# A change to a kernel

A Trainium2 kernel in Tile for eight cores. Each change is traced through the code before it is run; then its result is given, and at the end why.

## The reference

~~~python
import numpy as np
import jax
import jax.numpy as jnp
def _softmax(x, axis=-1):
    return jax.nn.softmax(x, axis=axis)
def _gelu(x):
    return jax.nn.gelu(x, approximate=True)
def _silu(x):
    return jax.nn.silu(x)
def _sigmoid(x):
    return jax.nn.sigmoid(x)
def _layernorm(x, axis=-1, eps=1e-5):
    m = jnp.mean(x, axis=axis, keepdims=True)
    v = jnp.var(x, axis=axis, keepdims=True)
    return (x - m) / jnp.sqrt(v + eps)
def _scatter_add(tgt, idx, src, axis=0):
    return tgt.at[idx].add(src)
def _segment_sum(src, seg, n):
    return jax.ops.segment_sum(src, seg, n)
kernel_name = 'mk_conv_preact_d1_conv_nchw256_988218'
def setup_float32(seed: int = 0):
    np.random.seed(seed)
    _w = jnp.asarray
    def _rec_inputs():
        import jax
        import jax.numpy as jnp
        _gk = jax.random.key(0)
        x = -0.000125 + 0.9999 * jax.random.normal(jax.random.fold_in(_gk, 1), (8, 256, 128, 128), jnp.float32)
        return x
    x = _rec_inputs()
    def _L0_conv_setup():
        import jax, jax.numpy as jnp
        import numpy as np
        B, C, H, W = (8, 256, 128, 128)
        HEADS = 16
        HEADC = C // HEADS
        EPS = 1e-05
        def _layernorm(x, w, b):
            mean = jnp.mean(x, axis=-1, keepdims=True)
            std = jnp.std(x, axis=-1, keepdims=True, ddof=1)
            return (x - mean) / (std + EPS) * w + b
        key = jax.random.key(0)
        k1, k2 = jax.random.split(key)
        x = jax.random.normal(k1, (B, C, H, W), dtype=jnp.float32)
        w_qkv = jax.random.normal(k2, (3 * C, C), dtype=jnp.float32) * (1.0 / np.sqrt(C))
        b_qkv = jnp.zeros((3 * C,), dtype=jnp.float32)
        kln_w = jnp.ones((HEADS, HEADC), dtype=jnp.float32)
        kln_b = jnp.zeros((HEADS, HEADC), dtype=jnp.float32)
        vln_w = jnp.ones((HEADS, HEADC), dtype=jnp.float32)
        vln_b = jnp.zeros((HEADS, HEADC), dtype=jnp.float32)
        return {'x': x, 'w_qkv': w_qkv, 'b_qkv': b_qkv, 'kln_w': kln_w, 'kln_b': kln_b, 'vln_w': vln_w, 'vln_b': vln_b}
    _L0_conv_all = _L0_conv_setup()
    _L0_conv_in = {k: v for k, v in _L0_conv_all.items() if k in ('w_qkv', 'b_qkv', 'kln_w', 'kln_b', 'vln_w', 'vln_b', )}
    del _L0_conv_all
    return {
        "x": x,
        "L0_conv_w_qkv": _L0_conv_in["w_qkv"],
        "L0_conv_b_qkv": _L0_conv_in["b_qkv"],
        "L0_conv_kln_w": _L0_conv_in["kln_w"],
        "L0_conv_kln_b": _L0_conv_in["kln_b"],
        "L0_conv_vln_w": _L0_conv_in["vln_w"],
        "L0_conv_vln_b": _L0_conv_in["vln_b"],
    }
def reference_float32(x, L0_conv_w_qkv, L0_conv_b_qkv, L0_conv_kln_w, L0_conv_kln_b, L0_conv_vln_w, L0_conv_vln_b):
    import jax
    import jax.numpy as jnp
    def _L0_conv_ref(x, w_qkv, b_qkv, kln_w, kln_b, vln_w, vln_b):
        import jax, jax.numpy as jnp
        import numpy as np
        B, C, H, W = (8, 256, 128, 128)
        HEADS = 16
        HEADC = C // HEADS
        EPS = 1e-05
        def _layernorm(x, w, b):
            mean = jnp.mean(x, axis=-1, keepdims=True)
            std = jnp.std(x, axis=-1, keepdims=True, ddof=1)
            return (x - mean) / (std + EPS) * w + b
        b, c, h, w = x.shape
        n = h * w
        qkv = jnp.einsum('bchw,oc->bhwo', x, w_qkv) + b_qkv
        qkv = qkv.reshape(b, n, HEADS, -1)
        q, k, v = jnp.split(qkv, 3, axis=-1)
        k = _layernorm(k, kln_w, kln_b)
        v = _layernorm(v, vln_w, vln_b)
        kv = jnp.einsum('bnhd,bnhe->bhde', k, v) / n
        out = jnp.einsum('bnhd,bhde->bnhe', q, kv)
        out = out.reshape(b, h, w, c).transpose(0, 3, 1, 2)
        return out
    def _gn(v, G=32, eps=1e-5):
        B_, C_, H_, W_ = v.shape
        g = v.reshape(B_, G, C_ // G, H_, W_)
        m = jnp.mean(g, axis=(2, 3, 4), keepdims=True)
        s = jnp.var(g, axis=(2, 3, 4), keepdims=True)
        return ((g - m) / jnp.sqrt(s + eps)).reshape(v.shape)
    def _ln_c(v, eps=1e-6):
        m = jnp.mean(v, axis=1, keepdims=True)
        s = jnp.var(v, axis=1, keepdims=True)
        return (v - m) / jnp.sqrt(s + eps)
    def _ln_t(v, eps=1e-5):
        m = jnp.mean(v, axis=-1, keepdims=True)
        s = jnp.var(v, axis=-1, keepdims=True)
        return (v - m) / jnp.sqrt(s + eps)
    def _to_tokens(v):
        B_, C_, H_, W_ = v.shape
        return v.reshape(B_, C_, H_ * W_).transpose(0, 2, 1)
    def _from_tokens(t, like):
        B_, C_, H_, W_ = like.shape
        return t.transpose(0, 2, 1).reshape(B_, C_, H_, W_)
    x = x + _L0_conv_ref(_gn(x), L0_conv_w_qkv, L0_conv_b_qkv, L0_conv_kln_w, L0_conv_kln_b, L0_conv_vln_w, L0_conv_vln_b)
    return x
_drawn_inputs = setup_float32
def setup_float32(seed=0):
    import zlib
    import numpy as np
    out = dict(_drawn_inputs(seed))
    spreads = {'L0_conv_b_qkv': (0.0, 0.1),
     'L0_conv_kln_w': (1.0, 0.2),
     'L0_conv_kln_b': (0.0, 0.1),
     'L0_conv_vln_w': (1.0, 0.2),
     'L0_conv_vln_b': (0.0, 0.1)}
    factors = {}
    for name, (base, spread) in spreads.items():
        noise = np.random.default_rng([zlib.crc32(name.encode()), seed]).standard_normal(out[name].shape)
        drawn = base * np.exp(spread * noise) if base else spread * noise
        out[name] = jnp.asarray(drawn.astype(out[name].dtype))
    for name, factor in factors.items():
        out[name] = (out[name] * factor).astype(out[name].dtype)
    return out
def setup_inputs():
    return {k: jnp.asarray(v).astype(jnp.bfloat16) for k, v in setup_float32(0).items()}
def reference(**inputs):
    out = reference_float32(**{k: v.astype(jnp.float32) for k, v in inputs.items()})
    return jax.tree.map(lambda v: v.astype(jnp.bfloat16), out)
~~~

## The kernel

This version passes the check below. Parts that the changes do not touch are left out, as marked.

~~~python
import ml_dtypes
import numpy as np
import concourse.bass as bass
from concourse import libnrt, mybir
from concourse.libnrt import get_dma_mask_from_physical
BF = mybir.dt.bfloat16
F32 = mybir.dt.float32
AF = mybir.ActivationFunctionType
ALU = mybir.AluOpType
AX = mybir.AxisListType
ET = mybir.EngineType
B, C, HW = 8, 256, 16384
NCORE = 8
TOK = HW // NCORE
HEADS, D = 16, 16
NS = 8
CT = 512
FREE_INC = 2
NX = 4
NG = 4
GN_EPS, LN_EPS = 1e-5, 1e-5
def input_shard_spec():
    return {"x": (None, None, ("core_a", "core_b", "hbm"), None)}
def _constants():
# ... lines 25 to 28 left out
    rm = np.zeros((16, 16), np.float32)
    rm[:15, :15] = np.eye(15)
    rm[15, :15] = -1
    b = {}
    for side, base in (("k", 16), ("v", 32), ("q", 0)):
        m = np.zeros((3, 128, 128), np.float32)
        for row in range(384):
            h, w = row // 48, row % 48 - base
            if 0 <= w < 16:
                for d in range(16):
                    center = 0.0 if side == "q" else 1 / 16
                    m[row // 128, row % 128, d * 8 + h] = (d == w) - center
        b["P" + side] = m.transpose(1, 0, 2).reshape(128, 384)
# ... lines 42 to 47 stand in the diff
    b["esel"] = esel
    b["eselT"] = np.tile(esel.T, (8, 1))
    par = np.zeros((128, 2, 128), np.float32)
    for a in range(2):
# ... lines 52 to 58 stand in the diff
    hsame = (ho_h[:, None] == dh_h[None, :]).astype(np.float32)
    f["rmnat"] = hsame * rm[ho_o][:, dh_d]
    f["e15nat"] = hsame * (dh_d[None, :] == 15)
    f["ident32"] = np.eye(128, dtype=np.float32)
    def pack(t):
        at, off = {}, 0
        for n, v in t.items():
            at[n] = (off, off + v.shape[1])
            off += v.shape[1]
        return at, np.concatenate(list(t.values()), axis=1)
    return pack(b), pack(f)
class Task:
    def __init__(self, eng, dur, fn, deps=(), pri=0.0, ring=None, frees=None, other=None):
        self.eng, self.dur, self.fn, self.pri, self.ring = eng, dur, fn, pri, ring
        self.other = other
        self.deps = [(d, None) if isinstance(d, Task) else d for d in deps if d is not None]
        self.users, self.left, self.start, self.end = [], 0, None, None
        self.takers = []
# ... lines 77 to 84 left out
def plan(tasks):
# ... lines 86 to 113 left out
    while len(order) < len(tasks):
        best = None
        for e, ts in avail.items():
# ... lines 117 to 120 left out
            first = min(at for at, _ in can)
# ... lines 122 to 153 left out
def kernel(tc, ins, outs):
# ... lines 155 to 158 left out
    V, A, T, G, S = nc.vector, nc.scalar, nc.tensor, nc.gpsimd, nc.sync
    (bat, btab), (fat, ftab) = _constants()
    bdram = nc.inline_tensor(btab.astype(ml_dtypes.bfloat16), name="ctab_b")
    fdram = nc.inline_tensor(ftab.astype(np.float32), name="ctab_f")
    with (
        tc.sbuf_pool(name="main", bufs=1) as mp,
        tc.sbuf_pool(name="work", bufs=2) as wp,
        tc.psum_pool(name="kvps", bufs=2) as kvpp,
        tc.psum_pool(name="gps", bufs=1) as gpp,
        tc.psum_pool(name="ops", bufs=3) as opp,
    ):
        xt = [mp.tile([128, 2, TOK], BF, name=f"x{b}") for b in range(B)]
        xn = [mp.tile([128, 2, TOK], BF, name=f"xn{i}") for i in range(NX)]
        NY = 3
# ... lines 173 to 179 stand in the diff
        WT = mp.tile([128, 2, 512], BF, name="WT")
        Wq2 = mp.tile([128, 2, 256], BF, name="Wq2")
        bq2 = mp.tile([128, 2], BF, name="bq2")
        BvT = mp.tile([128, 2, 128], BF, name="BvT")
        biasm = mp.tile([128, 512], BF, name="biasm")
        lnw = mp.tile([16, 4, 16], BF, name="lnw")
        bnat = mp.tile([16, 48], BF, name="bnat")
        vnat = mp.tile([128, 2, 2], BF, name="vnat")
        bcol = mp.tile([128, 6], BF, name="bcol")
        tok = mp.tile([16, 1], F32, name="tok")
        gneps = mp.tile([128, 1], F32, name="gneps")
        act0 = mp.tile([128, 1], F32, name="act0")
        def sync_dep(one, other):
            tc.add_manual_dep(
                one.ins,
                other.ins.name,
                mybir.DependencyInfo(mybir.DependencyClass.Sync, mybir.DependencyReason.DATA),
                reason="bounds the transfers in flight",
            )
        cb = lambda n: ctb[:, bat[n][0] : bat[n][1]]
        cf = lambda n: ctf[:, fat[n][0] : fat[n][1]]
        pid = S.partition_id()
        xsrc = [x_in[b].rearrange("(a p) h w -> p a (h w)", p=128) for b in range(B)]
        for a in range(2):
# ... lines 204 to 213 stand in the diff
            G.dma_start(out=bcol[:], in_=b_in[:].rearrange("(t p) -> p t", p=128))
            for i, n in enumerate(("kln_w", "kln_b")):
                G.dma_start(out=lnw[:, i, :], in_=ins["L0_conv_" + n][:, :])
            G.dma_start(out=bnat[:], in_=b_in[:].rearrange("(h w) -> h w", w=48))
            for i, n in enumerate(("vln_w", "vln_b")):
                G.dma_start(
# ... lines 220 to 232 stand in the diff
            return opp.tile(shape, dt, name=name, tag="o")
        tasks = []
        def task(*a, **k):
# ... lines 236 to 242 stand in the diff
        scratch = xn[2][:].rearrange("p a t -> p (a t)").bitcast(F32)
        def setup_tasks():
            def proj_w(ct):
                def pe():
                    ps = live["psw", ct] = small([128, 2, 2, 128], "psw")
                    for si, side in enumerate("kv"):
                        for a in range(2):
                            for rt in range(3):
                                T.matmul(
                                    ps[:, si, a, :],
                                    lhsT=wnat[:, a * 3 + rt, ct * 128 : (ct + 1) * 128],
                                    rhs=cb("P" + side)[:, rt * 128 : (rt + 1) * 128],
                                    start=rt == 0,
                                    stop=rt == 2,
                                )
                def act():
                    A.activation(
# ... lines 260 to 271 stand in the diff
                    for a in range(2):
                        at = si * 256 + a * 128
                        for rt in range(3):
                            T.matmul(
                                ps[:, at : at + 128],
                                lhsT=bcol[:, a * 3 + rt : a * 3 + rt + 1],
                                rhs=cb("P" + side)[:, rt * 128 : (rt + 1) * 128],
                                start=rt == 0,
                                stop=rt == 2,
# ... lines 281 to 299 stand in the diff
            o = a * 1024
            uv = scratch[:, o : o + 514].rearrange("p (i c) -> p i c", i=2)
            wq = scratch[:, o + 520 : o + 777]
            xv = scratch[:, o + 784 : o + 912]
            pm = wp.tile([128, 3, 16], F32, name="pm")
            pc = wp.tile([128, 3], F32, name="pc")
            vf = wp.tile([128, 2], F32, name="vf")
            xw = wp.tile([128, 128], F32, name="xw")
            sel = cb("parsel")[0:16, a * 128 : (a + 1) * 128]
            def par_pe():
                ps = live["par", a] = small([128, 48], "pspar")
                T.matmul(
                    ps[:, 0:32], lhsT=sel, rhs=lnw[:, 0:2, :].rearrange("p i d -> p (i d)"), start=True, stop=True
# ... lines 313 to 323 left out
            def value_rows():
# ... lines 325 to 328 left out
            def q_pe():
                ps = live["wq", a] = small([128, 256], "pswq")
# ... lines 331 to 340 left out
            def q_scale():
                G.tensor_scalar(out=wq[:, 256:257], in0=pc[:, 2:3], scalar1=1 / HW, scalar2=None, op0=ALU.mult)
                for i in range(2):
                    G.tensor_scalar(out=uv[:, i, :], in0=wq, scalar1=pc[:, i : i + 1], scalar2=None, op0=ALU.mult)
            def v_pe():
                ps = live["bv", a] = small([128, 128], "psbv")
                T.matmul(ps[:], lhsT=xv, rhs=cf("ident32"), start=True, stop=True)
            def v_copy():
                A.activation(out=BvT[:, a, :], in_=live["bv", a][:], func=AF.Copy)
            def u_pe():
                ps = live["wq2", a] = small([128, 257], "pswq2")
                T.matmul(ps[:], lhsT=cf("rc"), rhs=uv[:, 0, :], start=True, stop=False)
                T.matmul(ps[:], lhsT=cf("rb"), rhs=uv[:, 1, :], start=False, stop=True)
# ... lines 354 to 438 stand in the diff
                A.activation(out=m2[:], in_=m2[:], func=AF.Sqrt, bias=gneps[:])
            def inv():
                nonlocal sb
                sb = wp.tile([128, 2, 2], F32, name="stb")
# ... lines 443 to 464 stand in the diff
                    in_=xt[b][:, a, lo:hi],
                    func=AF.Identity,
                    bias=sb[:, a, 1:2],
                    scale=sb[:, a, 0:1],
                )
            def norm_v(a, lo, hi):
# ... lines 471 to 480 stand in the diff
                before += [projected[4 * (b - NX) + g, 1] for g in range(4)]
            elif b == 2:
                before = list(outw)
            for q in range(4):
                pri = -1400 + q if b == 0 else TAU * (4 * b + q) - 9
# ... lines 486 to 501 stand in the diff
        def kv_tasks(j):
            b, g = j // 4, j % 4
# ... lines 504 to 512 stand in the diff
                                ps[:, t, :],
                                lhsT=xn[b % NX][:, ct, at : at + 128],
                                rhs=WT[:, ct, :],
                                start=ct == 0,
# ... lines 517 to 522 stand in the diff
                    A.activation(
                        out=ysq[j][:, pr * 8 : pr * 8 + 8, :],
                        in_=live["kv", j, pr][:].rearrange("p t (s j) -> p (t s) j", j=128),
                        func=AF.Square,
                    )
                part = lambda: live["kv", j, pr][:].rearrange("p t (s j) -> p (t s) j", j=128)[:, :, 0:120]
                def copy():
                    A.activation(out=y[:, pr * 8 : pr * 8 + 8, 0:120], in_=part(), func=AF.Copy)
                def copy_v():
                    V.tensor_copy(out=y[:, pr * 8 : pr * 8 + 8, 0:120], in_=part())
                return pe, square, copy, copy_v
            sqs, cps = [], []
# ... lines 535 to 590 stand in the diff
                            lhsT=y[:, t * 4 + 2 + a, :],
                            rhs=y[:, t * 4 + a, :],
                            start=g == 0 and t == 0 and a == 0,
# ... lines 594 to 610 stand in the diff
            key = -1000 + b
            loc = {}
            def mask():
                loc["gm"] = wp.tile([128, 2, 128], BF, name="gmk")
                V.tensor_tensor(out=loc["gm"][:], in0=gtile[b][:], in1=mask2, op=ALU.mult)
            def fold():
                loc["ps"] = small([16, 256], "psge")
                T.matmul(
                    loc["ps"][:], lhsT=cb("esel"), rhs=loc["gm"][:].rearrange("p a j -> p (a j)"), start=True, stop=True
                )
            def copy():
                loc["gs"] = wp.tile([16, 256], BF, name="gs")
                A.activation(out=loc["gs"][:], in_=loc["ps"][:], func=AF.Copy)
            def send():
                r = gr[b % NG]
                inc = cc.remote_dma_broadcast_einops(
                    r[:], loc["gs"][:], remote_sem=cc.sems[8 + b], repeat="R p f -> S (R p) f"
                )
                cc.wait_inc(cc.sems[8 + b], inc, acquire=[r[:]])
            def total():
# ... lines 631 to 655 left out
            def times_b():
                loc["c"] = small([128, 2], "psc")
                for a in range(2):
                    T.matmul(
                        loc["c"][:, a : a + 1], lhsT=loc["mm"][:, a, :], rhs=bq2[:, a : a + 1], start=True, stop=True
                    )
            def a_copy():
                loc["at"] = wp.tile([128, 2, 256], BF, name="at")
                A.activation(out=loc["at"][:], in_=loc["a"][:].rearrange("p c a o -> p c (a o)"), func=AF.Copy)
            def c_copy():
                loc["co"] = wp.tile([128, 2], F32, name="co")
                V.tensor_copy(out=loc["co"][:], in_=loc["c"][:])
                amat[b] = loc
            t = masked[b] = task("V", 0.34, mask, [grams[4 * b + 3]], pri=key)
# ... lines 670 to 676 stand in the diff
            p = task("P", 0.3, times_q, [t], pri=key, ring="o")
            a = task("A", 0.5, a_copy, [p, *(o1[k] for k in range(8 * b - 16, 8 * b - 8) if k >= 0)], pri=key, frees=p)
            p = task("P", 0.05, times_b, [t], pri=key, ring="o")
            c = task("V", 0.07, c_copy, [p], pri=key, frees=p)
            chained[b] = [a, c]
        amat, sent, stored = {}, {}, {}
        def out_tasks(k):
            b, q = k // 8, k % 8
            a, s0 = q // 4, q % 4 * CT
            dst = xt[b][:, a, s0 : s0 + CT]
            loc = {}
            def pe():
                loc["ps"] = opp.tile([128, CT], F32, name="po", tag="o")
                for ct in range(2):
                    T.matmul(
                        loc["ps"][:],
                        lhsT=amat[b]["at"][:, ct, a * 128 : (a + 1) * 128],
                        rhs=xn[b % NX][:, ct, s0 : s0 + CT],
                        start=ct == 0,
                        stop=ct == 1 and k % 2 == 0,
                    )
                if k % 2:
                    T.matmul(loc["ps"][:], lhsT=cb("ident"), rhs=dst, start=False, stop=True)
# ... lines 700 to 702 left out
                    V.scalar_tensor_tensor(out=dst, in0=loc["ps"][:], scalar=co, in1=dst, op0=ALU.add, op1=ALU.add)
# ... lines 704 to 714 left out
        def send_chunk(k):
# ... lines 716 to 718 left out
            arrive = cc.sems[16 + s]
            free = cc.sems[16 + NS + s]
            src = xt[b][:, a, t * CT : (t + 1) * CT]
            dst = slot[s]
            phys = libnrt.logical_to_physical_core_id
            for arm in tc.SwitchCoreId([ET.Pool], n=128):
                r = arm.logical % 8
                root = phys(arm.logical - r)
                if r == 0:
                    masks = [get_dma_mask_from_physical(phys(arm.logical + i), root) for i in range(1, 8)]
                    if k >= NS:
                        cc.remote_sem_update_broadcast(free, release=[dst[:]])
                        cc.wait_inc(free, FREE_INC, acquire_for_writing=[tok[:]])
                    else:
                        cc.wait_entry_barrier(synchronizes=[])
                    cc.wait_inc(arrive, sum(m.bit_count() for m in masks), acquire=[dst[:]])
                else:
                    if k >= NS:
                        cc.wait_inc(free, FREE_INC, block_collective=True)
                    cc.remote_dma(
                        dst[:, r - 1, :],
                        src,
                        remote_sem=arrive,
# ... lines 742 to 752 left out
        with (
            tc.manual_schedule(engines={ET.PE, ET.Activation, ET.DVE, ET.Pool, ET.SP}),
            tc.collective(replica_groups=[list(range(8))], shared_outs=shared, sems=16 + 2 * NS) as cc,
# ... lines 756 to 769 left out
~~~

## The check

Each version is built for the chip and then run in the instruction-level simulator with its race detector on. The run must end, and the outputs must be finite and agree with the reference within bounds. A version can fail by a data race, a semaphore race, a deadlock, NaN or inf, wrong values, a read of memory that it has not written, or a refusal by the build. The simulator fills memory that was never written with NaN and refuses most reads of bytes that still belong to an earlier tile. Tile gives a tile its slot at its first write; tiles of one tag take their slots in the order in which the code first writes them, while other ready work may be reordered; a deadlock over slots is found when the kernel is built.

## Change 1, to the kernel above

~~~diff
--- before.py
+++ after.py
@@ -42,6 +42,8 @@
     ones2 = np.zeros((128, 128), np.float32)
     ones2[[0, 32]] = 1
     b["ones2"] = ones2
+    neg = np.zeros((128, 1), np.float32)
+    neg[0] = -1
     b["mask"] = same
     b["ident"] = np.eye(128, dtype=np.float32)
     esel = (dh_d[:, None] == np.arange(16)[None, :]).astype(np.float32)
@@ -52,7 +54,9 @@
         for j in range(128):
             par[8 * a + dh_h[j], a, j] = 1
     b["parsel"] = par.reshape(128, 256)
+    b["neg"] = neg
     f = {"gm": (p[:, None] // 8 == p[None, :] // 8) / (8.0 * NCORE)}
+    f["gmh"] = f["gm"] / 2
     f["dmask"] = esel
     f["rc"] = same * rm[dh_d][:, dh_d]
     f["rb"] = same * (dh_d[None, :] == 15)
@@ -173,7 +177,7 @@
         yb = [mp.tile([128, 16, 128], BF, name=f"y{i}") for i in range(NY)]
         slot = [mp.tile([128, 7, CT], BF, name=f"slot{i}") for i in range(NS)]
         gr = [mp.tile([128, 256], BF, name=f"gr{i}") for i in range(NG)]
-        gnr = [mp.tile([128, 8, 4], F32, name=f"gnr{i}") for i in range(B)]
+        gnr = [mp.tile([128, 8, 4 if i else 8], F32, name=f"gnr{i}") for i in range(B)]
         ctb = mp.tile([128, btab.shape[1]], BF, name="ctb")
         ctf = mp.tile([128, ftab.shape[1]], F32, name="ctf")
         wnat = mp.tile([128, 6, 256], BF, name="wnat")
@@ -204,10 +208,10 @@
             for h in range(2):
                 S.dma_start(out=xt[0][:, a, h * 1024 : h * 1024 + 1024], in_=xsrc[0][:, a, h * 1024 : h * 1024 + 1024])
         S.dma_start(out=wnat[:], in_=w_in[:, :].rearrange("(t p) c -> p t c", p=128))
-        for n in (slice(0, 768), slice(768, btab.shape[1])):
-            S.dma_start(out=ctb[:, n], in_=bdram[:, n])
-        A.dma_start(out=ctf[:, 0:128], in_=fdram[:, 0:128])
-        A.dma_start(out=ctf[:, 128:], in_=fdram[:, 128:])
+        S.dma_start(out=ctb[:, 0:768], in_=bdram[:, 0:768])
+        S.dma_start(out=ctf[:, 0:256], in_=fdram[:, 0:256])
+        S.dma_start(out=ctb[:, 768:], in_=bdram[:, 768:])
+        S.dma_start(out=ctf[:, 256:], in_=fdram[:, 256:])
         V.memset(gneps[:], GN_EPS)
         A.activation(out=act0[:], in_=gneps[:], func=AF.Sqrt)
         with nc.allow_non_contiguous_dma(reason="small parameter vectors"):
@@ -220,13 +224,13 @@
                     out=vnat[:, :, i],
                     in_=ins["L0_conv_" + n][:, :].rearrange("(a h) o -> (h o) a", a=2),
                 )
-        before = None
-        for b in range(1, B):
-            for a in range(2):
-                load = S.dma_start(out=xt[b][:, a, :], in_=xsrc[b][:, a, :])
-                if b > 1:
-                    sync_dep(load, before)
-                before = load
+        def load_rest(after):
+            for b in range(1, B):
+                for a in range(2):
+                    load = S.dma_start(out=xt[b][:, a, :], in_=xsrc[b][:, a, :])
+                    if after is not None:
+                        sync_dep(load, after)
+                    after = load if b > 1 or a else None
         V.memset(tok[:], 0.0)
         V.memset(biasm[:], 0.0)
         def small(shape, name, dt=F32):
@@ -236,7 +240,7 @@
             t = Task(*a, **k)
             tasks.append(t)
             return t
-        FIRST = -800
+        FIRST = -950
         TAU = 5.6
         N = 4 * B
         live = {}
@@ -260,12 +264,7 @@
                         out=WT[:, ct, :], in_=live["psw", ct][:].rearrange("p s a j -> p (s a j)"), func=AF.Copy
                     )
                 return pe, act
-            begin = task("D", 8.5, lambda: None, pri=-1e6)
-            wt = []
-            for ct in range(2):
-                pe, act = proj_w(ct)
-                t = task("P", 1.28, pe, [(begin, 0)], pri=-2600, ring="o")
-                wt.append(task("A", 0.48, act, [t], pri=-2600, frees=t))
+            begin = task("D", 7.2, lambda: None, pri=-1e6)
             def bias_pe():
                 ps = live["psb"] = small([1, 512], "psb")
                 for si, side in enumerate("kv"):
@@ -281,19 +280,30 @@
                             )
             def bias_hi():
                 A.activation(out=biasm[0:1, :], in_=live["psb"][:], func=AF.Copy)
+            def bias_rest():
+                T.matmul(live["psb"][:], lhsT=cb("neg"), rhs=biasm[:], start=False, stop=True, skip_group_check=True)
             def bias_lo():
-                V.tensor_tensor(out=biasm[32:33, :], in0=live["psb"][:], in1=biasm[0:1, :], op=ALU.subtract)
-            pb = task("P", 1.2, bias_pe, [(begin, 0)], pri=-2500, ring="o")
-            hi = task("A", 0.48, bias_hi, [pb], pri=-1900)
-            lo = task("V", 0.6, bias_lo, [hi], pri=-1450, frees=pb)
+                A.activation(out=biasm[32:33, :], in_=live["psb"][:], func=AF.Copy)
+            pb = task("P", 1.3, bias_pe, [(begin, 0)], pri=-2700, ring="o")
+            hi = task("A", 0.48, bias_hi, [pb], pri=-2700)
+            wt = []
+            for ct in range(2):
+                pe, act = proj_w(ct)
+                t = task("P", 1.28, pe, [(begin, 0)], pri=-2650 if ct == 0 else -1800, ring="o")
+                wt.append(task("A", 0.48, act, [t], pri=-2600, frees=t))
+            t = task("P", 0.43, bias_rest, [hi, wt[0]], pri=-2000)
+            lo = task("A", 0.48, bias_lo, [t], pri=-1900, frees=pb)
             def warm_pe(i):
                 def fn():
                     if i == 0:
                         live["warm"] = kvpp.tile([128, 2, 512], F32, name="kv")
                     T.matmul(live["warm"][:, i % 2, :], lhsT=cb("ones2"), rhs=WT[:, 0, :], start=True, stop=True)
                 return fn
-            for i in range(14):
-                task("P", 0.43, warm_pe(i), [wt[0]], pri=-700 + i, ring=None if i else "kv")
+            first = None
+            for i in range(4):
+                t = task("P", 0.43, warm_pe(i), [wt[0], first], pri=-1360, ring=None if i else "kv")
+                first = first or t
+            first.takers.append(t)
             return [*wt, lo, begin]
         outw = []
         def out_weight_tasks(a):
@@ -354,85 +364,141 @@
             def u_copy():
                 A.activation(out=Wq2[:, a, :], in_=live["wq2", a][:, 0:256], func=AF.Copy)
                 A.activation(out=bq2[:, a : a + 1], in_=live["wq2", a][:, 256:257], func=AF.Copy)
-            p0 = -1350 + a
-            p = task("P", 0.15, par_pe, [(begin, 2.0)], pri=p0, ring="o")
+            p0 = FIRST + 190 + (a + 0.9) * TAU
+            p = task("P", 0.15, par_pe, [(begin, 2.5)], pri=p0, ring="o")
             m = task("V", 0.12, par_mask, [p], pri=p0, frees=p)
             c = task("V", 0.12, par_sum, [m], pri=p0)
-            vr = task("L", 2.5, value_rows, [(begin, 2.0)], pri=p0)
-            qp = task("P", 0.4, q_pe, [(begin, 2.0)], pri=p0, ring="o")
+            vr = task("L", 2.5, value_rows, [(begin, 2.5)], pri=p0)
+            qp = task("P", 0.4, q_pe, [(begin, 2.5)], pri=p0, ring="o")
             qc = task("A", 0.26, q_copy, [qp], pri=p0, frees=qp)
             qs = task("L", 2.5, q_scale, [qc, c], pri=p0)
             vp = task("P", 0.4, v_pe, [vr], pri=p0, ring="o")
             vc = task("A", 0.16, v_copy, [vp], pri=p0, frees=vp)
-            p0 = FIRST + 3.4 * TAU + a
+            p0 = FIRST + 190 + 3.4 * TAU + a
             up = task("P", 1.1, u_pe, [qs], pri=p0, ring="o")
             uc = task("A", 0.35, u_copy, [up], pri=p0, frees=up)
             outw.extend((vc, uc))
         last_aggr = {}
         def load_time(b, a, q):
             if b == 0:
-                return 3.0 + 0.9 * (2 * a + q // 2)
-            return 9.0 + 2 * a if b == 1 else 16.0 + 3.5 * (2 * (b - 2) + a)
+                return 2.8 + 0.8 * (2 * a + q // 2)
+            return 12.5 + 2 * a if b == 1 else 18.0 + 3.5 * (2 * (b - 2) + a)
         xnt = {}
         o1 = {}
         projected = {}
         def gn_tasks(b):
             s6 = mv = r = g = m2 = sb = None
-            key = -1500 if b == 0 else FIRST + 2 * TAU if b == 1 else -300
+            key = -1500 if b == 0 else FIRST + 1.5 * TAU if b == 1 else -300
             pieces = []
             def stat(a, q):
                 def fn():
                     nonlocal s6, mv
                     if a == 0 and q == 0:
                         s6 = wp.tile([128, 2, 4, 6], F32, name="s6")
-                        mv = wp.tile([128, 2, 2], F32, name="mv")
+                        mv = wp.tile([128, 4, 2], F32, name="mv")
                     V.bn_stats(out=s6[:, a, q, :], in_=xt[b][:, a, q * 512 : (q + 1) * 512])
                 return fn
-            base = (FIRST + 0.5 * TAU, 1.0) if b == 1 else (TAU * (4 * b - 5), 1.4)
+            base = (FIRST + 0.3 * TAU, 1.0) if b == 1 else (TAU * (4 * b - 5), 1.4)
             prev = last_aggr.get(b - 2)
-            for i in range(8):
+            def whole(square):
+                def fn():
+                    A.activation(
+                        out=xn[3][:, int(square), 0:1024],
+                        in_=xt[0][:, 0, 1024:2048],
+                        func=AF.Square if square else AF.Copy,
+                        scale=1 / 32 if square else 1 / 1024,
+                        accum_out=mv[:, 1, int(square) : int(square) + 1],
+                    )
+                return fn
+            halves = [(a, q) for a in range(2) for q in range(4) if b or a or q < 2]
+            for i, (a, q) in enumerate(halves):
                 arrive = task("G", 0.0, lambda: None, pri=0)
                 pieces.append(
                     task(
                         "V",
                         0.6,
-                        stat(i // 4, i % 4),
-                        [(arrive, load_time(b, i // 4, i % 4)), prev, pieces[0] if pieces else None],
+                        stat(a, q),
+                        [(arrive, load_time(b, a, q)), prev, pieces[0] if pieces else None],
                         pri=-1500 if b == 0 else base[0] + base[1] * i,
                     )
                 )
-            def aggr(a):
+            sums = []
+            if b == 0:
+                for square in (False, True):
+                    arrive = task("G", 0.0, lambda: None, pri=0)
+                    sums.append(task("A", 0.95, whole(square), [(arrive, 3.6), pieces[0]], pri=-3000))
+            def aggr(u):
                 def fn():
-                    V.bn_aggr(out=mv[:, a, :], in_=s6[:, a, :, :])
+                    src = s6[:, u, :, :] if b else s6[:, u // 2, u % 2 * 2 : u % 2 * 2 + 2, :]
+                    V.bn_aggr(out=mv[:, u, :], in_=src)
                 return fn
-            def sq():
-                nonlocal e2
-                e2 = wp.tile([128, 2, 1], F32, name="e2")
-                V.tensor_tensor(out=e2[:], in0=mv[:, :, 0:1], in1=mv[:, :, 0:1], op=ALU.mult)
-            e2 = None
-            def add():
-                V.tensor_tensor(out=mv[:, :, 1:2], in0=mv[:, :, 1:2], in1=e2[:], op=ALU.add)
+            added = None
+            def sq(lo, hi):
+                def fn():
+                    live["e2", b, lo] = wp.tile([128, 2, 1], F32, name="e2")
+                    V.tensor_tensor(
+                        out=live["e2", b, lo][:, 0 : hi - lo, :],
+                        in0=mv[:, lo:hi, 0:1],
+                        in1=mv[:, lo:hi, 0:1],
+                        op=ALU.mult,
+                    )
+                return fn
+            def add(lo, hi):
+                def fn():
+                    nonlocal added
+                    added = V.tensor_tensor(
+                        out=mv[:, lo:hi, 1:2],
+                        in0=mv[:, lo:hi, 1:2],
+                        in1=live["e2", b, lo][:, 0 : hi - lo, :],
+                        op=ALU.add,
+                    )
+                return fn
             def send():
                 inc = cc.remote_dma_broadcast_einops(
-                    gnr[b][:], mv[:].rearrange("p a s -> p (a s)"), remote_sem=cc.sems[b], repeat="R p f -> S p R f"
+                    gnr[b][:],
+                    mv[:, 0 : 2 if b else 4, :].rearrange("p a s -> p (a s)"),
+                    remote_sem=cc.sems[b],
+                    repeat="R p f -> S p R f",
                 )
                 cc.wait_inc(cc.sems[b], inc, acquire=[gnr[b][:]])
+                if b == 0:
+                    load_rest(added)
             def red():
                 nonlocal r
-                r = wp.tile([128, 4], F32, name="gnred")
-                V.tensor_reduce(out=r[:], in_=gnr[b][:].rearrange("p r f -> p f r"), axis=AX.X, op=ALU.add)
+                r = wp.tile([128, 2, 2], F32, name="gnred")
+                if b:
+                    V.tensor_reduce(
+                        out=r[:].rearrange("p a s -> p (a s)"),
+                        in_=gnr[b][:].rearrange("p r f -> p f r"),
+                        axis=AX.X,
+                        op=ALU.add,
+                    )
+                else:
+                    V.tensor_reduce(
+                        out=r[:].rearrange("p a (s o) -> p a s o", o=1),
+                        in_=gnr[b][:].rearrange("p r (a u s) -> p a s r u", a=2, u=2),
+                        axis=AX.XY,
+                        op=ALU.add,
+                    )
             def mean_pe():
-                ps = live["gn", b] = small([128, 4], "psst")
-                T.matmul(ps[:], lhsT=cf("gm"), rhs=r[:], start=True, stop=True)
+                ps = live["gn", b] = small([128, 2, 2], "psst")
+                T.matmul(
+                    ps[:].rearrange("p a s -> p (a s)"),
+                    lhsT=cf("gm" if b else "gmh"),
+                    rhs=r[:].rearrange("p a s -> p (a s)"),
+                    start=True,
+                    stop=True,
+                )
             def mean():
-                nonlocal g, m2
-                g = wp.tile([128, 2, 2], F32, name="gng")
+                nonlocal g
+                g = wp.tile([128, 2, 1], F32, name="gng")
+                V.tensor_copy(out=g[:], in_=live["gn", b][:, :, 0:1])
+            def mean2():
+                nonlocal m2
                 m2 = wp.tile([128, 2, 1], F32, name="gnm2")
-                V.tensor_copy(out=g[:], in_=live["gn", b][:].rearrange("p (a s) -> p a s", s=2))
-            def mean2():
-                V.tensor_tensor(out=m2[:], in0=g[:, :, 0:1], in1=g[:, :, 0:1], op=ALU.mult)
+                V.tensor_tensor(out=m2[:], in0=g[:], in1=g[:], op=ALU.mult)
             def var():
-                V.tensor_tensor(out=m2[:], in0=g[:, :, 1:2], in1=m2[:], op=ALU.subtract)
+                V.tensor_tensor(out=m2[:], in0=live["gn", b][:, :, 1:2], in1=m2[:], op=ALU.subtract)
             def clamp():
                 V.tensor_scalar(out=m2[:], in0=m2[:], scalar1=0.0, scalar2=None, op0=ALU.max)
             def std():
@@ -443,22 +509,32 @@
                 V.reciprocal(out=sb[:, :, 0:1], in_=m2[:])
             def shift():
                 V.scalar_tensor_tensor(
-                    out=sb[:, :, 1:2], in0=g[:, :, 0:1], scalar=-1.0, in1=sb[:, :, 0:1], op0=ALU.mult, op1=ALU.mult
-                )
-            a0 = task("V", 0.1, aggr(0), pieces[:4], pri=key)
-            a1 = task("V", 0.1, aggr(1), pieces[4:], pri=key)
-            t = task("V", 0.07, sq, [a0, a1], pri=key)
-            t = task("V", 0.07, add, [t], pri=key)
+                    out=sb[:, :, 1:2], in0=g[:], scalar=-1.0, in1=sb[:, :, 0:1], op0=ALU.mult, op1=ALU.mult
+                )
+            if b == 0:
+                t = task("V", 0.1, aggr(0), pieces[:2], pri=key)
+                t = task("V", 0.07, sq(0, 1), [t], pri=key)
+                early = task("V", 0.07, add(0, 1), [t], pri=key)
+                t0 = task("V", 0.1, aggr(2), pieces[2:4], pri=key)
+                t1 = task("V", 0.1, aggr(3), pieces[4:], pri=key)
+                t = task("V", 0.07, sq(2, 4), [t0, t1], pri=key)
+                t = task("V", 0.07, add(2, 4), [t, early], pri=key)
+            else:
+                t0 = task("V", 0.1, aggr(0), pieces[:4], pri=key)
+                t1 = task("V", 0.1, aggr(1), pieces[4:], pri=key)
+                t = task("V", 0.07, sq(0, 2), [t0, t1], pri=key)
+                t = task("V", 0.07, add(0, 2), [t], pri=key)
             last_aggr[b] = t
-            t = task("L", 0.05, send, [t], pri=key)
-            t = task("V", 0.1, red, [(t, 4.0)], pri=key)
-            p = task("P", 0.05, mean_pe, [t], pri=key - 600, ring="o")
-            t = task("V", 0.07, mean, [p], pri=key, frees=p)
-            for fn in (mean2, var, clamp):
-                t = task("V", 0.07, fn, [t], pri=key)
+            t = task("L", 0.05, send, [t, *sums], pri=key - 3000)
+            t = task("V", 0.12, red, [(t, (2.0, 3.0, 3.6)[b] if b < 3 else 8.0)], pri=key)
+            p = task("P", 0.22, mean_pe, [t], pri=key - 600, ring="o")
+            t = c = task("V", 0.07, mean, [p], pri=key, frees=p)
+            t = task("V", 0.07, mean2, [t], pri=key)
+            t = task("V", 0.07, var, [t], pri=key, frees=p)
+            t = task("V", 0.07, clamp, [t], pri=key)
             t = task("A", 0.19, std, [t], pri=key)
             t = task("V", 0.08, inv, [t], pri=key)
-            t = task("V", 0.07, shift, [t], pri=key)
+            shifted = task("V", 0.07, shift, [t], pri=key if b else -1390)
             def norm_a(a, lo, hi):
                 A.activation(
                     out=xn[b % NX][:, a, lo:hi],
@@ -471,10 +547,10 @@
                 V.tensor_scalar(
                     out=xn[b % NX][:, a, lo:hi],
                     in0=xt[b][:, a, lo:hi],
-                    scalar1=sb[:, a, 0:1],
-                    scalar2=sb[:, a, 1:2],
-                    op0=ALU.mult,
-                    op1=ALU.add,
+                    scalar1=g[:, a, :],
+                    scalar2=sb[:, a, 0:1],
+                    op0=ALU.subtract,
+                    op1=ALU.mult,
                 )
             before = [o1[k] for k in range(8 * (b - NX), 8 * (b - NX) + 8)] if b >= NX else []
             if b >= NX:
@@ -486,16 +562,12 @@
                 parts = []
                 for a in range(2):
                     span = (a, q * 512, q * 512 + 512)
-                    parts.append(
-                        task(
-                            "V",
-                            0.32,
-                            lambda span=span: norm_v(*span),
-                            [t, *before],
-                            pri=pri,
-                            other=("A", 0.71, lambda span=span: norm_a(*span)),
-                        )
-                    )
+                    on_a = ("A", 0.71, lambda span=span: norm_a(*span))
+                    if b == 0 and q == 0:
+                        n = task("V", 0.32, lambda span=span: norm_v(*span), [t], pri=pri)
+                    else:
+                        n = task("V", 0.32, lambda span=span: norm_v(*span), [shifted, *before], pri=pri, other=on_a)
+                    parts.append(n)
                 xnt[b, q] = parts
         gtile, ysq, sdev = {}, {}, {}
         summed, summed_first, grams, masked = {}, {}, {}, {}
@@ -504,9 +576,11 @@
             pri = TAU * j + (FIRST if b == 0 else 0)
             y = yb[j % NY]
             def project(pr):
-                def pe():
-                    ps = live["kv", j, pr] = kvpp.tile([128, 2, 512], F32, name="kv")
-                    for t in range(2):
+                def pe(t):
+                    def fn():
+                        if t == 0:
+                            live["kv", j, pr] = kvpp.tile([128, 2, 512], F32, name="kv")
+                        ps = live["kv", j, pr]
                         at = g * 512 + pr * 256 + t * 128
                         for ct in range(2):
                             T.matmul(
@@ -517,6 +591,7 @@
                                 stop=False,
                             )
                         T.matmul(ps[:, t, :], lhsT=cb("ones2"), rhs=biasm[:], start=False, stop=True)
+                    return fn
                 def square():
                     if pr == 0:
                         ysq[j] = wp.tile([128, 16, 128], BF, name="sq")
@@ -535,56 +610,84 @@
             for pr in range(2):
                 pe, square, copy, copy_v = project(pr)
                 prev = projected.get((j, 0) if pr else (j - 1, 1))
-                p = task("P", 1.58, pe, [*kvw, *xnt[b, g], prev], pri=pri + 2 * pr, ring="kv")
-                projected[j, pr] = p
-                sqs.append(task("A", 0.9, square, [p, summed_first.get(j - 2)], pri=pri + 2 * pr, frees=p))
-                cps.append(
-                    task(
-                        "A", 0.85, copy, [p, grams.get(j - NY)], pri=pri + 2 * pr + 0.1, frees=p, other=("V", 1.08, copy_v)
-                    )
-                )
-            sq = lambda: ysq[j]
+                p0 = task("P", 0.79, pe(0), [*kvw, *xnt[b, g], prev], pri=pri + 2 * pr, ring="kv")
+                p = projected[j, pr] = task("P", 0.79, pe(1), [p0], pri=pri + 2 * pr)
+                sqs.append(task("A", 0.9, square, [p, summed_first.get(j - 2)], pri=pri + 2 * pr, frees=p0))
+                on_v = ("V", 1.08, copy_v)
+                c = task(
+                    "A",
+                    0.85,
+                    copy,
+                    [p, sqs[-1], grams.get(j - NY)],
+                    pri=pri + 2 * pr + 0.1,
+                    frees=p0,
+                    other=on_v if b else None,
+                )
+                cps.append(c)
+            rush = 3 if g < 3 else 200 if b == 0 else 40
+            units = ((0, 4),)
+            for lo, hi in units:
+                n = hi - lo
+                deps = [sqs[i] for i in range(lo // 2, hi // 2)]
+                fns = group_steps(j, lo, hi)
+                c = n / 4
+                t = task("V", 0.07 + 0.53 * c, fns[0], [*deps, summed.get(j - 1), summed.get(j)], pri=pri - rush)
+                summed_first[j] = t
+                t = task("V", 0.07 + 0.27 * c, fns[1], [t], pri=pri - rush)
+                t = task("V", 0.07 + 0.13 * c, fns[2], [t], pri=pri - rush)
+                t = summed[j] = task("V", 0.07 + 0.13 * c, fns[3], [t], pri=pri - rush)
+                t = task("A", 0.2, fns[4], [t], pri=pri - 50)
+                t = task("V", 0.06 + 0.08 * c, fns[5], [t, *(cps[i] for i in range(lo // 2, hi // 2))], pri=pri - rush)
+                t = task("V", 0.06 + 0.08 * c, fns[6], [t], pri=pri - rush)
+                t = task("V", 0.06 + 0.41 * c, fns[7], [t], pri=pri - rush)
+                t = task("V", 0.13 + 0.54 * c, fns[8], [t], pri=pri - rush)
+                prev = grams.get(j, grams.get(j - 1))
+                grams[j] = task("P", 0.55 * c + 0.02, fns[9], [t, prev, masked.get(b - 1)], pri=pri - rush)
+        def group_steps(j, lo, hi):
+            b, g = j // 4, j % 4
+            n, r0, r1 = hi - lo, lo * 4, hi * 4
+            y = yb[j % NY]
+            rows = slice(r0, r1)
             loc = {}
             def s1():
-                loc[1] = wp.tile([128, 16, 64], BF, name="t1", bufs=1)
-                V.tensor_tensor(out=loc[1][:], in0=sq()[:, :, 0:64], in1=sq()[:, :, 64:128], op=ALU.add)
+                q = ysq[j][:, rows, :]
+                loc[1] = wp.tile([128, 16, 64], BF, name="t1", bufs=1)[:, 0 : 4 * n, :]
+                V.tensor_tensor(out=loc[1], in0=q[:, :, 0:64], in1=q[:, :, 64:128], op=ALU.add)
             def s2():
-                loc[2] = wp.tile([128, 16, 32], BF, name="t2", bufs=1)
-                V.tensor_tensor(out=loc[2][:], in0=loc[1][:, :, 0:32], in1=loc[1][:, :, 32:64], op=ALU.add)
+                loc[2] = wp.tile([128, 16, 32], BF, name="t2", bufs=1)[:, 0 : 4 * n, :]
+                V.tensor_tensor(out=loc[2], in0=loc[1][:, :, 0:32], in1=loc[1][:, :, 32:64], op=ALU.add)
             def s3():
-                loc[3] = wp.tile([128, 16, 16], BF, name="t3", bufs=1)
-                V.tensor_tensor(out=loc[3][:], in0=loc[2][:, :, 0:16], in1=loc[2][:, :, 16:32], op=ALU.add)
+                loc[3] = wp.tile([128, 16, 16], BF, name="t3", bufs=1)[:, 0 : 4 * n, :]
+                V.tensor_tensor(out=loc[3], in0=loc[2][:, :, 0:16], in1=loc[2][:, :, 16:32], op=ALU.add)
             def s4():
-                loc[4] = wp.tile([128, 16, 8], F32, name="ss")
-                V.tensor_tensor(out=loc[4][:], in0=loc[3][:, :, 0:8], in1=loc[3][:, :, 8:16], op=ALU.add)
+                loc[4] = wp.tile([128, 16, 8], F32, name="ss")[:, 0 : 4 * n, :]
+                V.tensor_tensor(out=loc[4], in0=loc[3][:, :, 0:8], in1=loc[3][:, :, 8:16], op=ALU.add)
             def sqrt():
-                loc[5] = wp.tile([128, 16, 8], F32, name="sd")
-                A.activation(out=loc[5][:], in_=loc[4][:], func=AF.Sqrt, scale=1 / 15)
+                loc[5] = wp.tile([128, 16, 8], F32, name="sd")[:, 0 : 4 * n, :]
+                A.activation(out=loc[5], in_=loc[4], func=AF.Sqrt, scale=1 / 15)
             def e1():
-                V.tensor_scalar(out=y[:, :, 120:128], in0=loc[5][:], scalar1=LN_EPS, scalar2=None, op0=ALU.add)
+                V.tensor_scalar(out=y[:, rows, 120:128], in0=loc[5], scalar1=LN_EPS, scalar2=None, op0=ALU.add)
             def e2():
-                yv = y[:].rearrange("p (t s a) j -> p t s a j", s=2, a=2)
-                loc[6] = wp.tile([128, 4, 2, 8], F32, name="pr")
-                V.tensor_tensor(
-                    out=loc[6][:], in0=yv[:, :, 0, :, 120:128], in1=yv[:, :, 1, :, 120:128], op=ALU.mult
-                )
+                yv = y[:, rows, :].rearrange("p (t s a) j -> p t s a j", s=2, a=2)
+                loc[6] = wp.tile([128, 4, 2, 8], F32, name="pr")[:, 0:n]
+                V.tensor_tensor(out=loc[6], in0=yv[:, :, 0, :, 120:128], in1=yv[:, :, 1, :, 120:128], op=ALU.mult)
             def e3():
-                loc[7] = wp.tile([128, 4, 2, 8], BF, name="rp")
+                loc[7] = wp.tile([128, 4, 2, 8], BF, name="rp")[:, 0:n]
                 with nc.allow_low_precision(reason="bf16 operand of the scaling"):
-                    V.reciprocal(out=loc[7][:], in_=loc[6][:])
+                    V.reciprocal(out=loc[7], in_=loc[6])
             def e4():
                 for a in range(2):
-                    ka = y[:].rearrange("p (t s a) (d h) -> p t s a d h", s=2, a=2, h=8)[:, :, 0, a]
+                    ka = y[:, rows, :].rearrange("p (t s a) (d h) -> p t s a d h", s=2, a=2, h=8)[:, :, 0, a]
                     V.tensor_tensor(
                         out=ka,
                         in0=ka,
-                        in1=loc[7][:, :, a, :].rearrange("p t (o h) -> p t o h", o=1).broadcast_to([128, 4, 16, 8]),
+                        in1=loc[7][:, :, a, :].rearrange("p t (o h) -> p t o h", o=1).broadcast_to([128, n, 16, 8]),
                         op=ALU.mult,
                     )
             def gram():
-                if g == 0:
+                if g == 0 and lo == 0:
                     gtile[b] = gpp.tile([128, 2, 128], F32, name="gacc")
-                for t in range(4):
+                for t in range(lo, hi):
                     for a in range(2):
                         T.matmul(
                             gtile[b][:, a, :],
@@ -594,17 +697,7 @@
                             stop=g == 3 and t == 3,
                             skip_group_check=True,
                         )
-            rush = 40 if g == 3 else 3
-            t = summed_first[j] = task("V", 0.6, s1, [*sqs, summed.get(j - 1)], pri=pri - rush)
-            t = task("V", 0.34, s2, [t], pri=pri - rush)
-            t = task("V", 0.2, s3, [t], pri=pri - rush)
-            t = summed[j] = task("V", 0.2, s4, [t], pri=pri - rush)
-            t = task("A", 0.2, sqrt, [t], pri=pri - 50)
-            t = task("V", 0.14, e1, [t, *cps], pri=pri - rush)
-            t = task("V", 0.14, e2, [t], pri=pri - rush)
-            t = task("V", 0.47, e3, [t], pri=pri - rush)
-            t = task("V", 0.68, e4, [t], pri=pri - rush)
-            grams[j] = task("P", 0.55, gram, [t, grams.get(j - 1), masked.get(b - 1)], pri=pri - rush)
+            return s1, s2, s3, s4, sqrt, e1, e2, e3, e4, gram
         chained = {}
         def chain_tasks(b):
             mask2 = cb("mask").rearrange("p (o j) -> p o j", o=1).broadcast_to([128, 2, 128])
@@ -670,7 +763,7 @@
             p = task("P", 0.14, fold, [t], pri=key, ring="o")
             t = task("A", 0.27, copy, [p], pri=key, frees=p)
             t = task("L", 0.05, send, [t], pri=key)
-            p = task("P", 0.14, total, [(t, 2.6 if b == 0 else 4.5)], pri=key, ring="o")
+            p = task("P", 0.14, total, [(t, 3.6 if b == 0 else 7.0)], pri=key, ring="o")
             t = task("V", 0.34, spread, [p], pri=key, frees=p)
             p = task("P", 0.22, times_v, [t, *outw], pri=key, ring="o")
             t = task("V", 0.33, m_copy, [p], pri=key, frees=p)
~~~

### Trace

1. Hunks in order.
 - Constants: new bf16 table `neg` [128,1], row 0 = -1; new f32 table `gmh` = `gm`/2.
 - Tiles: `gnr[0]` grows to [128,8,8] F32.
 - Loads: `ctb` and `ctf` now all on `S`, split at 768 and 256. Loads of images 1..7 move into `load_rest`, called from image 0's `send`.
 - Setup: bias first, then the weight projections; `bias_rest` is added on the PE; `bias_lo` moves from `V` to `A`; warm matmuls go from 14 to 4.
 - `out_weight_tasks`: priorities only.
 - `gn_tasks`: image 0 uses four statistic units, one of them from ScalarE's `accum_out`; `mv` becomes [128,4,2]; `e2` is made per call; `g` holds only means; `var` reads PSUM; `norm_v` becomes (x-mean)*inv.
 - `kv_tasks`: projection split in two tasks; `group_steps` takes row slices; some delays change.

2. `neg`, written by whom. It sits after `parsel`, past column 768 of `ctb`, so `S.dma_start(out=ctb[:, 768:], ...)` writes it. Its [128,1] slice against `biasm[:]` [128,512] gives [1,512], which matches `psb`, exactly one 2 KiB bank. Both operands are bf16 in SBUF. Rows of `biasm` other than 0 come from `V.memset(biasm[:], 0.0)` and meet zero weights. The operands are legal and written.

3. Does `bias_rest` add to the bias, as its name requires? `bias_pe` issues twelve matmuls in four groups: `at = si * 256 + a * 128` gives at = 0, 128, 256, 384, each group with `start=rt==0`.
 - at=0: rt=0 clears the bank's written bits, then sets bits 0..127; rt=1 and rt=2 add there.
 - at=128: rt=0 starts again. The Trainium skill's PSUM page says such a first matmul clears the bits, not the data, over the whole 2 KiB bank on the quadrants written. Bits 0..127 are now clear, though their finished data remain; bits 128..255 are set.
 - at=256: bits 128..255 are cleared; 256..383 are set.
 - at=384: bits 256..383 are cleared; 384..511 are set.
 After the last group only columns 384..511 carry the bit. A plain read of all 512 columns still returns the right bias, which is why the old `bias_hi` and `bias_lo` worked.

4. Next comes `T.matmul(live["psb"][:], lhsT=cb("neg"), rhs=biasm[:], start=False, stop=True, skip_group_check=True)`. Without a start, each column adds where its bit is set and overwrites where it is clear. Let h be the bf16 rounding of bias B in row 0.
 - Columns 384..511: B - h, as intended.
 - Columns 0..383: 0 - h, so the bank then holds -h.
 `skip_group_check=True` removes the group check and does not alter the bits.

5. Could another matmul set the missing bits in between? `psb` keeps its own slot until `lo` (`frees=pb`), and two live PSUM tiles do not share a bank. ScalarE's read in `bias_hi` does not touch the bits. Nothing restores them, and dependencies fix the order: `bias_pe`, `bias_hi`, `bias_rest`, `bias_lo`.

6. What reaches the outputs? `bias_lo` copies the bank to `biasm[32:33, :]`. The projection adds `lhsT=cb("ones2"), rhs=biasm[:]`, with ones in rows 0 and 32, hence h + lo.
 - Columns 0..255 (both halves of k): h - h = 0.
 - Columns 256..383 (v, a=0): 0.
 - Columns 384..511 (v, a=1): B.
 So k loses its whole projection bias, and v loses it for half the heads. The bias is not zero here: `'L0_conv_b_qkv': (0.0, 0.1)` draws it with spread 0.1.

7. Is that large enough? Normalised k and v have unit scale per token. The mean over 16384 tokens of k_d*v_e holds a bias product near 0.1*0.1 = 0.01, beside weight correlations near 1/sqrt(256) = 0.06. Over 16 values of d with q near 1, losing the product shifts `out` by about 0.04 on an output of scale 1, about ten times a bf16 rounding step. Every image and token is affected. The bounds themselves are not printed, so a little room remains.

8. Does simulator behaviour support bank-wide clearing? The unchanged `gram` starts only with `start=g==0 and t==0 and a==0`, so the a=1 columns of `gacc` rely on the a=0 start having cleared them. The passing kernel needs the same rule.

9. Ring "o" has three slots. `psb` holds one while `t = task("P", 0.43, bias_rest, [hi, wt[0]], ...)` waits on `wt[0]`, which needs one more; `psw` for ct=1 can take the third. No cycle is printed there.

10. Image 0's statistics. Units 0, 2 and 3 use `bn_aggr`; `sq(0,1)` and `sq(2,4)` turn variance into E[x²]. Unit 1 gets sum(x/1024) and sum((x/32)²) = E[x²] from `accum_out`, and is correctly left out of `sq`. `mv` is allocated in the first `stat`, on which both sums depend through `pieces[0]`; `send` waits for `*sums`. Each unit covers 1024 tokens, so `gmh` supplies the extra half, and "p r (a u s) -> p a s r u" splits 8 as 2*2*2. The values agree.

11. `whole` dumps into `xn[3][:, 0..1, 0:1024]`, while the weight scratch is `xn[2]`. Image 3 rewrites `xn[3]` later, a same-tile dependency that Tile tracks.

12. `norm_v` reads `g` and `sb[:, a, 0:1]`; (x-mean)*inv equals the old form. Image 0's first pieces depend on `inv`, and the ScalarE form waits on `shifted`. `var` has one PSUM tensor input and one SBUF input, which VectorE allows, and `frees=p` holds the bank for it.

13. `load_rest(added)`: (1,0) waits on the add; (1,1) sees `None`; (2,0) waits on (1,1), and the rest chain on. Every image is still loaded, and no wait points backwards in the printed lines.

14. `group_steps` runs only with `units = ((0, 4),)`: rows 0..15, n = 4, the old shapes. PE order inside a projection is kept by `p0` before `p`. The bodies of `Task` and `plan` are left out, so ring handling there is not judged.

15. Weighing. No race, unwritten read or cycle follows from the printed lines, and all values stay finite. The fault of steps 3 to 6 occurs on every schedule: `bias_rest` overwrites three quarters of `psb`, cancelling the k bias and half the v bias. The forecast is a run that ends with finite outputs outside the bounds.

Verdict before the run: it gives wrong values (chance of passing: 7 in 100).

### Result

The version gave wrong values.

~~~text
AssertionError: relative error 6.467690e-02 > 2e-2
assert 0.06467690021854998 < 0.02
~~~

## Trying a fix

Steps 3 to 6 found this fault. The relative error 6.467690e-02 against 2e-2 is the lost bias: each `start=rt == 0` in `bias_pe` clears the written bits of the whole `psb` bank, so `bias_rest` overwrites columns 0..383. Only the first of the twelve matmuls may start.

~~~diff
--- before.py
+++ after.py
@@ -276,6 +276,7 @@
                                 lhsT=bcol[:, a * 3 + rt : a * 3 + rt + 1],
                                 rhs=cb("P" + side)[:, rt * 128 : (rt + 1) * 128],
-                                start=rt == 0,
+                                start=si == 0 and a == 0 and rt == 0,
                                 stop=rt == 2,
+                                skip_group_check=True,
                             )
             def bias_hi():
~~~

The one start clears all 512 columns; each later group overwrites its own clear columns at rt=0, adds at rt=1 and rt=2, and leaves its bits set. `bias_rest` then adds -h everywhere, leaving B - h. `skip_group_check=True` serves groups opened without a start, as in `gram`, which relies on the same clearing. No tile, dependency or order changes. The remaining risk is a second numeric fault that the lost bias hid, and it looks small. Chance of passing: 90 in 100.

The patched version passed the check.

The run confirms that one start over the bank was enough: the outputs agree with the reference, though the patched version was not run on a chip. The patch cures the fault and gives up nothing of change 1; `bias_rest` stays on TensorE and `bias_lo` on ScalarE. Another place to mend is `bias_lo`: with `bias_rest` taken out, it could subtract `biasm[0:1, :]` from the intact bank on VectorE as before, which takes that part of the change back. The change's other hunks were tested only together.

## Why change 1 failed

The rule is from the Trainium skill's PSUM page: a matmul with a start clears the written bits, not the data, over the whole bank on the quadrants written, and a later one without a start adds only where the bit is set. Before the change no matmul followed the four groups on `psb`; `bias_hi` and `bias_lo` only read it, and a read ignores the bits. A chip would compute the same wrong bias without an error, by the same page.

The trace in hindsight. The forecast of wrong values was right. Steps 3 and 4 decided it, and step 6 carried it to the outputs. Step 7's doubt about the bounds is settled; its estimate, "about 0.04 on an output of scale 1", was a rough guess at magnitude, not a count of the error. Step 14 left ring handling unjudged, since most of `plan` and part of `Task` are not printed, and step 9 found no cycle only in printed lines; the patched version passed, so neither stops it. Step 1 is false in one detail: it gives the change to `out_weight_tasks` as "priorities only", but the three delays after `begin` there also go from 2.0 to 2.5. Step 8 calls `gram` unchanged, but the change edits its `if g == 0` and its `range(4)`; its start condition stays as it was, and that is all that the step's argument needs. Neither slip has a part in the failure.

To carry over. When a matmul with `start=False` is added onto a PSUM bank filled by several groups that each start, work out which columns still carry the written bit after the last start; the others are overwritten, not added to, and `skip_group_check=True` does not change that.
